# A change to a kernel

A Trainium2 kernel in Tile. Each change is traced through the code before it is run; then its result is given, and at the end why.

## The inputs

From the reference program:

~~~python
kernel_name = 'mk_macaron_d1_jaxref_r4_257eb4'
_drawn_inputs = setup_inputs
def setup_inputs(seed: int=0):
    np.random.seed(seed)
    _w = jnp.asarray
    def _L0_attn_setup():
        import jax, jax.numpy as jnp
        import numpy as np
        MASK_VAL = -1000000000.0
        D_MODEL = 256
        N_HEADS = 16
        key = jax.random.key(seed)
        ks = jax.random.split(key, 7)
        b, n, d = (2, 512, D_MODEL)
        def xavier(k, shape):
            fan_in, fan_out = (shape[1], shape[0])
            lim = float(np.sqrt(6.0 / (fan_in + fan_out)))
            return jax.random.uniform(k, shape, jnp.float32, -lim, lim)
        return {'x': jax.random.normal(ks[0], (b, n, d), jnp.float32), 'Wq': xavier(ks[1], (d, d)), 'bq': jnp.zeros((d,), jnp.float32), 'Wkv': xavier(ks[2], (2 * d, d)), 'bkv': jnp.zeros((2 * d,), jnp.float32), 'Wo': xavier(ks[3], (d, d)), 'bo': jnp.zeros((d,), jnp.float32)}
    _L0_attn_in = _L0_attn_setup()
    def _L0_ffn_setup():
        import jax, jax.numpy as jnp
        import numpy as np
        CAPACITY_FACTOR = 1.25
        key = jax.random.key(seed)
        ks = jax.random.split(key, 6)
        B, S, H, E = (4, 1024, 256, 8)
        scale = 1.0 / np.sqrt(H)
        return {'tokens': jax.random.normal(ks[0], (B, S, H), dtype=jnp.float32), 'gate_w': jax.random.normal(ks[1], (E, H), dtype=jnp.float32) * scale, 'w1': jax.random.normal(ks[2], (E, H, H), dtype=jnp.float32) * scale, 'b1': jax.random.normal(ks[3], (E, H), dtype=jnp.float32) * 0.01, 'w2': jax.random.normal(ks[4], (E, H, H), dtype=jnp.float32) * scale, 'b2': jax.random.normal(ks[5], (E, H), dtype=jnp.float32) * 0.01}
    _L0_ffn_in = _L0_ffn_setup()
    _d = {'L0_attn_x': _L0_attn_in['x'], 'L0_attn_Wq': _L0_attn_in['Wq'], 'L0_attn_bq': _L0_attn_in['bq'], 'L0_attn_Wkv': _L0_attn_in['Wkv'], 'L0_attn_bkv': _L0_attn_in['bkv'], 'L0_attn_Wo': _L0_attn_in['Wo'], 'L0_attn_bo': _L0_attn_in['bo'], 'L0_ffn_gate_w': _L0_ffn_in['gate_w'], 'L0_ffn_w1': _L0_ffn_in['w1'], 'L0_ffn_b1': _L0_ffn_in['b1'], 'L0_ffn_w2': _L0_ffn_in['w2'], 'L0_ffn_b2': _L0_ffn_in['b2']}
    _x0 = _d['L0_attn_x']
    _d['L0_attn_x'] = jax.random.normal(jax.random.fold_in(jax.random.key(seed), 1), (8, 1024, 256), dtype=_x0.dtype)
    del _x0
    return _d
def setup_inputs(seed=0):
    import zlib
    import numpy as np
    out = dict(_drawn_inputs(seed))
    spreads = {'L0_attn_bq': (0.0, 0.8), 'L0_attn_bkv': (0.0, 0.1), 'L0_attn_bo': (0.0, 0.1)}
    factors = {}
    for name, (base, spread) in spreads.items():
        noise = np.random.default_rng([zlib.crc32(name.encode()), seed]).standard_normal(out[name].shape)
        drawn = base * np.exp(spread * noise) if base else spread * noise
        out[name] = jnp.asarray(drawn.astype(out[name].dtype))
    for name, factor in factors.items():
        out[name] = (out[name] * factor).astype(out[name].dtype)
    return out
~~~

## The kernel

This version passes the check below. Parts that the changes do not touch are left out, as marked.

~~~python
from collections import deque
from contextlib import ExitStack
from types import SimpleNamespace
import concourse.bass as bass
import concourse.tile as tile
from concourse import mybir
from concourse.masks import make_causal_mask, make_identity, make_upper_triangular
from concourse._compat import with_exitstack
F32 = mybir.dt.float32
F32R = mybir.dt.float32r
BF16 = mybir.dt.bfloat16
I32 = mybir.dt.int32
AF = mybir.ActivationFunctionType
ALU = mybir.AluOpType
AX = mybir.AxisListType
PSUM = bass.MemoryType.PSUM
DRAM = bass.MemoryType.DRAM
P = 128
EPS = 1e-5
MASK = -1e30
LOWEST = -3e38
TINY = 1.1754943508222875e-38
# ... lines 23 to 39 left out
):
    nc = tc.nc
    B, S, D = x.shape
    E = gate_w.shape[0]
    NTOK = B * S
    NT = NTOK // P
    TB = S // P
    DC = D // P
    NH = 16
    HD = D // NH
    NG = NH // 4
    CAP = int(1.25 * NTOK / E)
    ST = CAP // P
    assert CAP % P == 0 and DC == 2 and D == NH * HD and HD == 16
    QSCALE = HD ** -0.5
    on = SimpleNamespace(tensor=nc.tensor, vector=nc.vector, scalar=nc.scalar, gpsimd=nc.gpsimd, sync=nc.sync)
    NOSYNC = mybir.DependencyInfo(mybir.DependencyClass.NoSync, mybir.DependencyReason.DATA)
    const = ctx.enter_context(tc.tile_pool(name="const", bufs=1))
    xpool = ctx.enter_context(tc.tile_pool(name="xres", bufs=3))
    norm = ctx.enter_context(tc.tile_pool(name="norm", bufs=2))
    route = ctx.enter_context(tc.tile_pool(name="route", bufs=1))
    dram = ctx.enter_context(tc.tile_pool(name="dram", bufs=2, space=DRAM))
    spill = ctx.enter_context(tc.tile_pool(name="spill", bufs=1, space=DRAM))
    def x_tile(b, src, what):
        xb = xpool.tile([P, TB, D], F32, tag="x", name=f"x_{what}{b}")
        nc.sync.dma_start(out=xb, in_=src.rearrange("(j p) d -> p j d", p=P))
        return xb
    banks = {}
    def ffn_banks(stack, what):
        for tag, bufs in (("wide", 2), ("acc", 2), ("mm", 2)):
            banks[tag] = stack.enter_context(tc.tile_pool(name=f"ps_{tag}_{what}", bufs=bufs, space=PSUM))
    def wide(name):
        return banks["wide"].tile([P, 2, 512], F32, tag="wide", name=name)
    def acc(name):
        return banks["acc"].tile([P, 512], F32, tag="acc", name=name)
    def mm(name):
        return banks["mm"].tile([P, 512], F32, tag="mm", name=name)
    ident = const.tile([P, P], F32, name="ident")
    make_identity(nc, ident)
    ones = const.tile([P, P], F32, name="ones")
    nc.gpsimd.memset(ones, 1.0)
    half = const.tile([P, TB], F32, name="half")
    nc.gpsimd.memset(half, -0.5)
    iota_e = const.tile([P, E], F32, name="iota_e")
    nc.gpsimd.iota(iota_e, pattern=[[1, E]], base=0, channel_multiplier=0, allow_small_or_imprecise_dtypes=True)
    eye = const.tile([P, 2, P], BF16, name="eye")
    above = const.tile([P, 2, P], BF16, name="above")
    for t, op, fill in ((eye, ALU.not_equal, 1.0), (above, ALU.is_ge, MASK)):
        nc.gpsimd.memset(t, 0.0)
        for h in range(2):
            for c in range(2):
                part = t[64 * h : 64 * h + 64, c, :]
                nc.gpsimd.affine_select(
                    out=part, in_=part, pattern=[[-1, P]], compare_op=op, fill=fill, base=64 * c, channel_multiplier=1
                )
    takes = []
    for pr in range(2):
        rows = const.tile([P, 1], F32, name=f"rows{pr}")
        nc.gpsimd.memset(rows, 0.0)
        for k in range(2):
            for h in range(2):
                nc.gpsimd.affine_select(
                    out=rows, in_=rows, pattern=[[0, 1]], compare_op=ALU.not_equal, fill=1.0,
                    base=-(64 * h + 2 * pr + k), channel_multiplier=1,
                )
        take_m = const.tile([P, P], F32R, name=f"take{pr}")
        nc.vector.tensor_copy(take_m, rows.to_broadcast([P, P]))
        takes.append(take_m)
    wqT = const.tile([P, DC, D], F32, name="wqT")
    wkT = const.tile([P, DC, D], F32, name="wkT")
    wvT = const.tile([P, DC, D + E], F32, name="wvT")
    woT = const.tile([P, DC, D + E], F32, name="woT")
    gwT = wvT[:, :, D:]
    bqT = const.tile([P, DC], F32, name="bqT")
    bkT = const.tile([P, DC], F32, name="bkT")
    bias_cols = const.tile([P, 2, DC], F32, name="bias_cols")
    gate_sum = const.tile([P, E], F32, name="gate_sum")
    gate_off = const.tile([P, E], F32, name="gate_off")
    bo_all = const.tile([P, D], F32, name="bo_all")
    xw_d = spill.tile([B, S, D], F32, name="xw_d")
    def weights(pool, bank, transpose, matmul):
        def load(src):
            wsb = pool.tile([P, DC, D], F32, tag="wsb", name="wsb", bufs=4)
            nc.scalar.dma_start(out=wsb, in_=src.rearrange("(c p) d -> p c d", p=P))
            return wsb
# ... lines 125 to 128 left out
        gsb = const.tile([E, D], F32, name="gsb")
# ... lines 130 to 133 left out
        def turn(wsb, dst):
            pt = bank("pt_w")
            for kc in range(DC):
                for oc in range(DC):
                    transpose(pt[:, kc * D + oc * P : kc * D + (oc + 1) * P], wsb[:, oc, kc * P : (kc + 1) * P])
            on.scalar.copy(dst, pt.rearrange("p (c d) -> p c d", c=DC))
# ... lines 140 to 167 left out
        wide_b = pool.tile([P, 2, DC, P], F32, tag="wsb", name="wide_b", bufs=4)
        on.vector.tensor_copy(wide_b, bias_cols.unsqueeze(3).to_broadcast([P, 2, DC, P]))
        pt = bank("pt_b")
        for c in range(DC):
# ... lines 172 to 178 left out
    def expert_weights(pool):
        wexp = [pool.tile([P, E, DC, D], F32, name=f"w{k + 1}T") for k in range(2)]
        for e in range(E):
            for src, dst in ((w1, wexp[0]), (w2, wexp[1])):
                wsb = pool.tile([P, DC, D], F32, tag="wsb_e", name="wsb_e", bufs=4)
# ... lines 184 to 194 left out
    def ln_stats(xb, j, st, mv):
        on.vector.bn_stats(st[:, j, :], xb[:, j, :])
        on.vector.bn_aggr(mv[:, j, :], st[:, j, :])
    def ln_tiles(what, kind='n'):
        st = norm.tile([P, TB, 6], F32, tag=f"st{kind}", name=f"st_{what}")
        mv = norm.tile([P, TB, 2], F32, tag=f"mv{kind}", name=f"mv_{what}")
        return st, mv
    def ln_rstd(mv, what, kind='n'):
        n = mv.shape[1]
        ve = norm.tile([P, TB], F32, tag=f"ve{kind}", name=f"ve_{what}")
        on.gpsimd.tensor_scalar(ve[:, :n], mv[:, :, 1], EPS, None, ALU.add)
        rstd = norm.tile([P, TB], F32, tag=f"rstd{kind}", name=f"rstd_{what}")
        on.gpsimd.tensor_tensor(rstd[:, :n], ve[:, :n], half[:, :n], ALU.pow)
        return ve, rstd
    def ln_apply(dst, xb, j, mv, r):
        on.vector.tensor_scalar(dst, xb[:, j, :], mv[:, j, 0:1], r, ALU.subtract, ALU.mult)
    def choose(rp, tag, n, lg):
        def new(name, shape=(P, n, E), dt=F32):
            return rp.tile(list(shape), dt, tag=f"{name}{n}", name=f"{name}_{tag}")
        def over_e(a):
            return a.unsqueeze(2).to_broadcast([P, n, E])
        mx = new("mx", (P, n))
        on.vector.tensor_reduce(mx, lg, AX.X, ALU.max)
# ... lines 218 to 230 left out
        for k in range(2):
# ... lines 232 to 235 left out
            on.vector.scalar_tensor_tensor(
                cand, cand, -100.0, iota_e.unsqueeze(1).to_broadcast([P, n, E]), ALU.mult, ALU.add
            )
            first = new("first", (P, n))
# ... lines 240 to 249 left out
    def run(steps):
        while True:
            try:
                next(steps)
            except StopIteration as done:
                return done.value
    def tally_tile(layer):
        tally = route.tile([P, TB, E], F32, tag=f"tally{layer[0]}", name=f"tally{layer}")
        nc.gpsimd.memset(tally, 0.0)
        return tally
    def any_kept(layer, tally, ps):
        nc.tensor.matmul(
            ps[:, : TB * E], lhsT=ones, rhs=tally.rearrange("p t e -> p (t e)"), start=True, stop=True
        )
        counts = route.tile([P, E], F32, tag="counts", name=f"counts{layer}")
        nc.vector.tensor_reduce(counts, ps[:, : TB * E].rearrange("p (t e) -> p e t", e=E), AX.X, ALU.add)
        nc.vector.tensor_scalar(counts, counts, float(CAP), None, ALU.is_le)
        some = route.tile([P, 1], F32, tag=f"some{layer}", name=f"some{layer}")
        nc.vector.tensor_reduce(some, counts, AX.X, ALU.max)
        return some
    def flag(some, what):
        word = route.tile([P, 1], I32, tag="word", name=f"word_{what}")
        nc.vector.tensor_copy(word, some)
        return nc.values_load(word[0:1, 0:1], min_val=0, max_val=1)
    def routing(layer, logits, wts, slots, idx):
        with tc.tile_pool(name=f"rt{layer}", bufs=1) as rp:
            def new(name, shape=(P, NT, E), dt=F32, bufs=None):
                return rp.tile(list(shape), dt, tag=name, name=f"{name}_{layer}", bufs=bufs)
            def over_t(a):
                return a.unsqueeze(1).to_broadcast([P, NT, E])
            prob, ohs, both = run(choose(rp, f"r{layer}", NT, logits))
            before = new("before", (P, P))
            make_upper_triangular(nc, before, val=1.0, diag=False)
            def iota(name, n, step=1, channel=0):
                t = new(name, (P, n))
                nc.gpsimd.iota(
                    t, pattern=[[step, n]], base=0, channel_multiplier=channel, allow_small_or_imprecise_dtypes=True
                )
                return t
# ... lines 289 to 338 left out
            nc.vector.tensor_tensor(
                mt, both.rearrange("p t e -> p e t"), tok.unsqueeze(1).to_broadcast([P, E, NT]), ALU.mult
            )
            pslot = wide(f"pslot{layer}")
            by_hi = pslot[:ST].rearrange("a h (e l) -> a (h e) l", l=P)
            TC = 8
            for e in range(E):
                oh_hi = new("oh_hi", (P, NT, ST), bufs=2)
                nc.vector.tensor_tensor(
                    oh_hi,
                    hi[:, e, :].unsqueeze(2).to_broadcast([P, NT, ST]),
                    iota_a.unsqueeze(1).to_broadcast([P, NT, ST]),
                    ALU.is_equal,
                )
                nc.gpsimd.tensor_tensor(
                    oh_hi, oh_hi, mt[:, e, :].unsqueeze(2).to_broadcast([P, NT, ST]), ALU.mult
                )
                for t0 in range(0, NT, TC):
                    oh_lo = new("oh_lo", (P, TC, P), bufs=3)
                    nc.vector.tensor_tensor(
                        oh_lo,
                        lo[:, e, t0 : t0 + TC].unsqueeze(2).to_broadcast([P, TC, P]),
                        iota_p.unsqueeze(1).to_broadcast([P, TC, P]),
                        ALU.is_equal,
                    )
# ... lines 364 to 378 left out
    def experts(layer, w1T, w2T, b1T, xn_d, y_d, idx):
        with tc.tile_pool(name=f"ex{layer}", bufs=2) as ep:
            b2_all = ep.tile([P, E, D], F32, name=f"b2_all{layer}", bufs=1)
            nc.sync.dma_start(
                out=b2_all.rearrange("p e d -> p (e d)"),
                in_=b2.rearrange("e d -> (e d)").partition_broadcast(P),
            )
            for e in range(E):
                for s0 in range(0, ST, 4):
                    n = min(4, ST - s0)
                    w = n * P
                    tag = f"{layer}_{e}_{s0}"
                    xgT = ep.tile([P, DC, 512], F32, tag="xgT", name=f"xgT{tag}")
                    for j in range(0, n, 2):
                        pt = mm(f"ptx{tag}_{j}")
                        for i in range(2):
                            s = s0 + j + i
                            xg = ep.tile([P, D], F32, tag="xg", name=f"xg{layer}_{e}_{s}", bufs=8)
                            nc.gpsimd.indirect_dma_start(
# ... lines 398 to 413 left out
                    hT = ep.tile([P, DC, 512], F32, tag="hT", name=f"hT{tag}")
# ... lines 415 to 424 left out
                    ysb = ep.tile([P, 4, D], F32, tag="ysb", name=f"ysb{tag}")
                    for j in range(0, n, 2):
# ... lines 427 to 436 left out
                        nc.vector.tensor_tensor(
                            ysb[:, j : j + 2, :],
                            py.rearrange("p (i d) -> p i d", i=2),
                            b2_all[:, e : e + 1, :].to_broadcast([P, 2, D]),
                            ALU.add,
                        )
                    r0 = e * CAP + s0 * P
                    nc.sync.dma_start(
                        out=y_d[r0 : r0 + w, :].rearrange("(j p) d -> p j d", p=P), in_=ysb[:, :n, :]
                    )
    def gather_rows(what, t, pool, y_d, slots):
        rows = []
        for k in range(2):
            yg = pool.tile([P, D], F32, tag="yg", name=f"yg{what}_{t}_{k}", bufs=6)
# ... lines 451 to 456 left out
            )
            rows.append(yg)
        return rows
    def add_rows(rows, t, xj, wts):
        for k in range(2):
            nc.vector.scalar_tensor_tensor(xj, rows[k], wts[k][:, t : t + 1], xj, ALU.mult, ALU.add)
    def feed_forward(layer, logits, src, dst):
        stack = ExitStack()
        with stack:
            ffn_banks(stack, f"ffn{layer}")
            wpool = stack.enter_context(tc.tile_pool(name=f"wexp{layer}", bufs=1))
            wts = [wpool.tile([P, NT], F32, name=f"wt{k}_{layer}") for k in range(2)]
            slots = [wpool.tile([P, NT], I32, name=f"slot{k}_{layer}") for k in range(2)]
            idx = wpool.tile([P, E * ST], I32, name=f"idx_{layer}")
            xn_d = dram.tile([NTOK, D], F32, tag="xn_d", name=f"xn_d{layer}")
            y_d = dram.tile([E * CAP, D], F32, tag="y_d", name=f"y_d{layer}")
            wexp = expert_weights(wpool)
            b1sb = wpool.tile([E, D], F32, name="b1sb")
            nc.scalar.dma_start(out=b1sb, in_=b1)
            b1T = wpool.tile([P, DC, E], F32, name="b1T")
# ... lines 477 to 480 left out
            for b in range(B):
# ... lines 482 to 486 left out
                for j in range(TB):
                    xn = norm.tile([P, D], F32, tag="xn", name=f"xn_n{layer}_{b}_{j}", bufs=4)
                    ln_apply(xn, xb, j, mv, rstd[:, j : j + 1])
                    t = b * TB + j
                    nc.sync.dma_start(out=xn_d[t * P : (t + 1) * P, :], in_=xn)
            routing(layer, logits, wts, slots, idx)
            experts(layer, wexp[0], wexp[1], b1T, xn_d, y_d, idx)
            for b in range(B):
                xb = x_tile(b, src[b], f"z{layer}")
                for j in range(TB):
                    t = b * TB + j
                    add_rows(gather_rows(f"z{layer}", t, wpool, y_d, slots), t, xb[:, j, :], wts)
                nc.sync.dma_start(out=dst[b].rearrange("(j p) d -> p j d", p=P), in_=xb)
    def attention(run_no, src, dst, gate0, logits, tally):
        NU = B * NG
        VW = HD + 1
        FILLS = 3
        stack = ExitStack()
        with stack:
            ps_pair = stack.enter_context(tc.tile_pool(name=f"ps_pair{run_no}", bufs=3, space=PSUM))
            ps_sum = stack.enter_context(tc.tile_pool(name=f"ps_sum{run_no}", bufs=1, space=PSUM))
            ps_bank = stack.enter_context(tc.tile_pool(name=f"ps_bank{run_no}", bufs=1, space=PSUM))
            fixed = stack.enter_context(tc.tile_pool(name=f"fixed{run_no}", bufs=1))
            ap = stack.enter_context(tc.tile_pool(name=f"attn{run_no}", bufs=2))
            ap_route = stack.enter_context(tc.tile_pool(name=f"attn_route{run_no}", bufs=1))
            passing = stack.enter_context(tc.tile_pool(name=f"passing{run_no}", bufs=2, space=DRAM))
            last = {}
            class Lane:
                def __init__(self, engine, what):
                    self.engine, self.what = engine, what
                def __getattr__(self, op):
                    call = getattr(self.engine, op)
                    def pinned(*args, **kwargs):
                        i = call(*args, **kwargs)
                        if self.what in last:
                            tc.add_manual_dep(i.ins, last[self.what], NOSYNC, reason="the source's order")
                        last[self.what] = i.ins.name
                        return i
                    return pinned
            for what in ("tensor", "vector", "scalar", "gpsimd", "sync"):
                setattr(on, what, Lane(getattr(nc, what), what))
            def pair(name):
                return ps_pair.tile([P, 2, 512], F32, tag="pair", name=name)
            def bank(name):
                return ps_bank.tile([P, 512], F32, tag="bank", name=name)
            def matmul(out, lhsT, rhs, start=True, stop=True):
                on.tensor.matmul(out, lhsT=lhsT, rhs=rhs, start=start, stop=stop)
            def transpose(out, in_, n=P):
                on.tensor.transpose(out, in_, ident[:n, :n])
            def product(out, lhsT, rhs, start=True, stop=True):
                for r in range(0, P, 32):
                    matmul(out[r : r + 32], lhsT[:, r : r + 32], rhs, start, stop)
            xbs, xnTs, xns, lns, bases, ons = {}, {}, {}, {}, {}, {}
            sums_d, parts_d, invs = {}, {}, {}
            qks = [fixed.tile([P, 2, 2, S], F32R, name=f"qk{run_no}_{k}") for k in range(3)]
            negs = [[fixed.tile([P, 512], F32R, name=f"neg{run_no}_{k}_{hf}") for hf in range(2)] for k in range(2)]
            vaugs = [fixed.tile([P, TB, NH * VW + 32 - VW], F32, name=f"vaug{run_no}_{k}") for k in range(2)]
            def read(b, parts=1):
                xbs[b] = xpool.tile([P, TB, D], F32, tag="x", name=f"x_a{run_no}_{b}")
                n = TB // parts
                for j in range(0, TB, n):
                    on.sync.dma_start(
                        out=xbs[b][:, j : j + n], in_=src[b, j * P : (j + n) * P].rearrange("(j p) d -> p j d", p=P)
                    )
            def normed(b, jj):
                mv, ve, rstd = lns[b]
                for j in (2 * jj, 2 * jj + 1):
                    xn = xns[b, j] = norm.tile([P, D], F32, tag="xn", name=f"xn_a{b}_{j}", bufs=4)
                    on.gpsimd.tensor_scalar(
                        xn, xbs[b][:, j, :], mv[:, j, 0:1], rstd[:, j : j + 1], ALU.subtract, ALU.mult
                    )
                if b:
                    biased(b, jj)
            def biased(b, jj):
                part = xbs[b][:, 2 * jj : 2 * jj + 2, :]
                on.gpsimd.tensor_tensor(part, part, bo_all.unsqueeze(1).to_broadcast([P, 2, D]), ALU.add)
            def biased_late(b):
                for jj in range(TB // 2):
                    biased(b, jj)
                    yield
            def prepare(b):
                st, mv = ln_tiles(f"a{b}", "a")
                for j in range(TB):
                    ln_stats(xbs[b], j, st, mv)
                    yield
                lns[b] = (mv,) + ln_rstd(mv, f"a{b}", "a")
                yield
                normed(b, 0)
                yield
                normed(b, 1)
                yield
            def enter(b):
                xnT = xnTs[b] = ap.tile([P, DC, S], F32, tag="xnT", name=f"xnT{b}", bufs=1)
                for jj in range(TB // 2):
                    pt = bank(f"pta{b}_{jj}")
                    for i in range(2):
                        xn = xns.pop((b, 2 * jj + i))
                        for c in range(DC):
                            o = (c * 2 + i) * P
                            if b:
                                product(pt[:, o : o + P], xn[:, c * P : (c + 1) * P], ident)
                            else:
                                transpose(pt[:, o : o + P], xn[:, c * P : (c + 1) * P])
                    on.scalar.copy(
                        xnT[:, :, 2 * jj * P : (2 * jj + 2) * P], pt.rearrange("p (c w) -> p c w", c=DC)
                    )
                    if jj + 2 < TB // 2:
                        normed(b, jj + 2)
                    yield
            def project(b, gp):
                xnT = xnTs[b]
                parts = parts_d[b, gp] = passing.tile([2, 8, 2, HD, S], F32, tag=f"parts{gp}", name=f"parts{b}_{gp}")
                for s0 in range(0, S, 512):
                    for t, (wT, bT, scale) in enumerate(((wqT, bqT, QSCALE), (wkT, bkT, 1.0))):
                        pq = bank(f"pq{b}_{gp}_{s0}_{t}")
                        for o in (0, 256):
                            for c in range(DC):
                                product(
                                    pq[:, o : o + 256],
                                    wT[:, c, gp * P : (gp + 1) * P],
                                    xnT[:, c, s0 + o : s0 + o + 256],
                                    start=(c == 0),
                                    stop=(c == DC - 1),
                                )
                                if (c, o) != (DC - 1, 256):
                                    yield
                        whole = ap.tile([P, 512], F32, tag="whole", name=f"whole{b}_{gp}_{s0}_{t}")
                        high = ap.tile([P, 512], F32R, tag="high", name=f"high{b}_{gp}_{s0}_{t}", bufs=3)
                        low = ap.tile([P, 512], F32R, tag="low", name=f"low{b}_{gp}_{s0}_{t}", bufs=3)
                        on.scalar.activation(whole, pq, AF.Identity, bias=bT[:, gp : gp + 1], scale=scale)
                        on.scalar.copy(high, whole)
                        on.gpsimd.tensor_tensor(low.bitcast(F32), whole, high.bitcast(F32), ALU.subtract)
                        for c, part in enumerate((high, low)):
                            on.sync.dma_start(out=parts[t, :, c, :, s0 : s0 + 512], in_=part.bitcast(F32))
                        yield
            def fetch(u, s0=0, w=S):
                b, g = divmod(u, NG)
                gp, k = divmod(g, 2)
                cols = slice(s0, s0 + w)
                for pr in range(2):
                    for h in range(2):
                        rows = qks[u % 3][64 * h : 64 * h + 64].bitcast(F32)
                        q, k_ = (parts_d[b, gp][t, 4 * k + 2 * pr + h] for t in range(2))
                        on.sync.dma_start(
                            out=rows[:, 0, pr, cols],
                            in_=q.rearrange("c d s -> (c d) s")[:, cols].unsqueeze(0).to_broadcast([2, 2 * HD, w]),
                        )
                        yield 3
                        for c in range(2):
                            on.sync.dma_start(
                                out=rows[32 * c : 32 * c + 32, 1, pr, cols],
                                in_=k_[c][:, cols].unsqueeze(0).to_broadcast([2, HD, w]),
                            )
                            yield 2
            def values_of(b):
                xb, xnT = xbs[b], xnTs[b]
                lg = (
                    gate0[0][:, b * TB : (b + 1) * TB, :]
                    if gate0 is not None
                    else ap_route.tile([P, TB, E], F32, tag="lg", name=f"lg{b}")
                )
                for j in range(TB):
                    pv = bank(f"pv{b}_{j}")
                    for c in range(DC):
                        product(
                            pv[:, : D + E],
                            xnT[:, c, j * P : (j + 1) * P],
                            wvT[:, c, :],
                            start=(c == 0),
                            stop=(c == DC - 1),
                        )
                        if c + 1 < DC:
                            yield
                    on.scalar.copy(
                        vaugs[b % 2][:, j, : NH * VW].rearrange("p (h r) -> p h r", r=VW)[:, :, :HD],
                        pv[:, :D].rearrange("p (h r) -> p h r", r=HD),
                    )
                    on.scalar.copy(lg[:, j, :], pv[:, D : D + E])
                    yield
                mv, ve, rstd = lns.pop(b)
                base = bases[b] = ap_route.tile([P, TB, E], F32, tag="base", name=f"base{b}", bufs=3)
                scaled = ap_route.tile([P, TB, E], F32, tag="scaled", name=f"scaled{b}")
                def over_e(a):
                    return a.unsqueeze(2).to_broadcast([P, TB, E])
                def over_t(a):
                    return a.unsqueeze(1).to_broadcast([P, TB, E])
                std = norm.tile([P, TB], F32, tag="std", name=f"std{b}")
                on.gpsimd.tensor_tensor(std, ve, rstd, ALU.mult)
                on.gpsimd.tensor_tensor(base, over_e(mv[:, :, 0]), over_t(gate_sum), ALU.mult)
                on.gpsimd.tensor_tensor(scaled, lg, over_e(std), ALU.mult)
                on.gpsimd.tensor_tensor(base, base, scaled, ALU.add)
                on.gpsimd.tensor_tensor(base, base, over_t(gate_off), ALU.add)
            def gate_first(b):
                if gate0 is not None:
                    lg = gate0[0][:, b * TB : (b + 1) * TB, :]
                    both = (yield from choose(ap_route, f"f{b}", TB, lg))[2]
                    on.vector.tensor_tensor(gate0[1], gate0[1], both, ALU.add)
            def m_steps(u):
                q, k = qks[u % 3][:, 0], qks[u % 3][:, 1]
                mxs = {}
                def fill(ib, j0, pr):
                    hf, i = divmod(ib, 4)
                    w = min(512, (ib + 1) * P - j0)
                    last_part = j0 + w == (ib + 1) * P
                    sm = pair(f"sm{u}_{ib}_{j0}_{pr}")
                    for h in range(2):
                        r = 64 * h
                        matmul(
                            sm[:, h, :w],
                            q[r : r + 64, pr, ib * P : (ib + 1) * P],
                            k[r : r + 64, pr, j0 : j0 + w],
                            start=True,
                            stop=not last_part,
# ... lines 700 to 711 left out
                    if hf not in mxs:
                        mxs[hf] = ap.tile([P, 2, 2, 2, 4], F32, tag="mx", name=f"mx{u}_{hf}", bufs=3)
                    on.vector.tensor_reduce(mxs[hf][:, j0 // 512, :, pr, i], sm[:, :, :w], AX.X, ALU.max)
                todo = [(ib, 0) for ib in (3, 2, 1, 0)]
                todo += [(ib, 0) for ib in (4, 5, 6, 7)] + [(ib, 512) for ib in (7, 6, 5, 4)]
                steps = [lambda ib=ib, j0=j0, pr=pr: fill(ib, j0, pr) for ib, j0 in todo for pr in range(2)]
                def settle(hf):
                    mx = mxs[hf]
                    if hf:
                        on.vector.tensor_tensor(mx[:, 0], mx[:, 0], mx[:, 1], ALU.max)
                    neg = ap.tile([P, 2, 2, 2, 4], F32R, tag="mneg", name=f"mneg{u}_{hf}")
                    high, low = neg[:, :, :, 0, :], neg[:, :, :, 1, :]
                    on.vector.tensor_scalar(high, mx[:, 0], -1.0, None, ALU.mult)
                    on.vector.scalar_tensor_tensor(
                        low.bitcast(F32), mx[:, 0], -1.0, high.bitcast(F32), ALU.mult, ALU.subtract
                    )
                    side = ap.tile([P, 32], F32, tag="mside", name=f"mside{u}_{hf}")
                    on.vector.transpose(side, neg.bitcast(F32).rearrange("p a b c d -> p (a b c d)"))
                    rows = passing.tile([8, 512], F32, tag="rows", name=f"rows{u}_{hf}")
                    on.sync.dma_start(out=rows.rearrange("c (i s q) -> s c i q", i=4, s=4), in_=side)
                    yield 6
                    for h in range(2):
                        on.sync.dma_start(
                            out=negs[u % 2][hf][64 * h : 64 * h + 4].bitcast(F32), in_=rows[4 * h : 4 * h + 4]
                        )
                return steps, settle
            owed = deque()
            count = [0]
            def e_steps(u):
                b, g = divmod(u, NG)
                q, k = qks[u % 3][:, 0], qks[u % 3][:, 1]
                pav = {}
                def fill(hf, jb, pr, pTs):
                    off = max(0, jb - 4 * hf) * P
                    w = 512 - off
                    sc = pair(f"sc{u}_{hf}_{jb}_{pr}")
                    q0 = hf * 512 + off
                    for h in range(2):
                        r = 64 * h
                        matmul(
                            sc[:, h, :w],
                            k[r : r + 64, pr, jb * P : (jb + 1) * P],
                            q[r : r + 64, pr, q0 : q0 + w],
                            start=True,
                            stop=False,
                        )
                    for h in range(2):
                        r = 64 * h
                        matmul(
                            sc[:, h, :w],
                            takes[pr][r : r + 64, :],
                            negs[u % 2][hf][r : r + 64, off:],
                            start=False,
                            stop=True,
                        )
                    pT = pTs[pr] = ap.tile([P, 2, 512], F32, tag="pT", name=f"pT{u}_{hf}_{jb}_{pr}", bufs=6)
                    on.scalar.activation(pT[:, :, :w], sc[:, :, :w], AF.Exp)
                    if jb >= 4 * hf:
# ... lines 770 to 777 left out
                        )
                    if pr == 1:
                        cuts = [(0, w)] if w <= 256 or jb == 0 else [(0, w // 2), (w // 2, w)]
                        for n, cut in enumerate(cuts):
                            end = n + 1 == len(cuts)
                            owed.append((count[0] + (5 if jb >= 4 * hf else 3), lambda cut=cut, end=end: values(hf, jb, pTs, cut, end)))
                def values(hf, jb, pTs, cut, whole):
                    if hf not in pav:
                        pav[hf] = ps_sum.tile([P, 512], F32, tag="sum", name=f"pav{u}_{hf}")
                    off = max(0, jb - 4 * hf) * P
                    for h in range(4):
                        r = 32 * h
                        v0 = (4 * g + h) * VW
                        matmul(
                            pav[hf][r : r + 32, off + cut[0] : off + cut[1]],
                            vaugs[b % 2][:, jb, v0 : v0 + 32],
                            pTs[h // 2][:, h % 2, cut[0] : cut[1]],
                            start=(jb == 0),
                            stop=(jb == 4 * hf + 3),
                        )
                    if jb == 4 * hf + 3 and whole:
                        if g == 0 and hf == 0:
                            sums_d[b] = passing.tile([NH, 32, S], F32, tag="sums", name=f"sums{b}")
                        att = ap.tile([P, 512], F32, tag="att", name=f"att{u}_{hf}")
                        on.scalar.copy(att, pav.pop(hf))
                        on.sync.dma_start(
                            out=sums_d[b].rearrange("h r s -> (h r) s")[g * P : (g + 1) * P, hf * 512 : hf * 512 + 512],
                            in_=att,
                        )
                steps = []
                for hf in range(2):
                    for jb in range(4 * hf + 4):
                        pTs = {}
                        for pr in range(2):
                            steps.append(lambda hf=hf, jb=jb, pr=pr, pTs=pTs: fill(hf, jb, pr, pTs))
                return steps
            def divide(b, gp, hf):
                if b not in ons:
                    ons[b] = ap.tile([P, DC, S], F32, tag="on", name=f"on{b}", bufs=1)
                s = slice(512 * hf, 512 * hf + 512)
                heads = sums_d[b][8 * gp : 8 * gp + 8, :, s]
                row = ons[b][:, gp, s]
                few = ap.tile([P, 32], F32, tag="few", name=f"few{b}_{gp}_{hf}")
                on.sync.dma_start(out=few, in_=heads[:, HD, :].rearrange("h (k s) -> h k s", s=32))
                on.sync.dma_start(out=row, in_=heads[:, :HD])
                yield 10
                on.vector.reciprocal(few, few)
                yield 2
                inv = passing.tile([8, 512], F32, tag="inv", name=f"inv{b}_{gp}_{hf}")
                on.sync.dma_start(out=inv.rearrange("h (k s) -> h k s", s=32), in_=few)
                yield 6
                rs = ap.tile([P, 512], F32, tag="rs", name=f"rs{b}_{gp}_{hf}")
                on.sync.dma_start(out=rs, in_=inv.unsqueeze(1).to_broadcast([8, HD, 512]))
                yield 10
                on.gpsimd.tensor_tensor(row, row, rs, ALU.mult)
                yield 1
            def in_gaps(steps):
                for lag in steps:
                    for _ in range((lag + 1) // 2):
                        yield
            gate_lns = {}
            def leave(b, tiles=range(TB)):
                xb = xbs[b]
                if b not in gate_lns:
                    gate_lns[b] = ln_tiles(f"g{b}", "g")
                st, mv = gate_lns[b]
                lg = logits[:, b * TB : (b + 1) * TB, :]
                for j in tiles:
                    px = bank(f"px{b}_{j}")
                    for c in range(DC):
                        product(
                            px[:, : D + E],
                            ons[b][:, c, j * P : (j + 1) * P],
                            woT[:, c, :],
                            start=(c == 0),
                            stop=(c == DC - 1),
                        )
                        if c + 1 < DC:
                            yield
                    on.vector.tensor_tensor(xb[:, j, :], px[:, :D], xb[:, j, :], ALU.add)
                    on.vector.tensor_tensor(lg[:, j, :], px[:, D : D + E], bases[b][:, j, :], ALU.add)
                    ln_stats(xb, j, st, mv)
                    if j + 1 == TB // 2:
                        on.sync.dma_start(
                            out=dst[b, : S // 2].rearrange("(j p) d -> p j d", p=P), in_=xb[:, : TB // 2]
                        )
                    if j + 1 == TB:
                        on.sync.dma_start(
                            out=dst[b, S // 2 :].rearrange("(j p) d -> p j d", p=P), in_=xb[:, TB // 2 :]
                        )
                        xbs.pop(b)
                        bases.pop(b)
                        ons.pop(b)
                    yield
            def regate(b):
                st, mv = gate_lns.pop(b)
                ve, rstd = ln_rstd(mv, f"g{b}", "g")
                yield
                lg = logits[:, b * TB : (b + 1) * TB, :]
                mean = ap_route.tile([P, TB, E], F32, tag="scaled", name=f"mean{b}")
                on.gpsimd.tensor_tensor(
                    mean,
                    mv[:, :, 0].unsqueeze(2).to_broadcast([P, TB, E]),
                    gate_sum.unsqueeze(1).to_broadcast([P, TB, E]),
                    ALU.mult,
                )
                on.gpsimd.tensor_tensor(lg, lg, mean, ALU.subtract)
                on.gpsimd.tensor_tensor(lg, lg, rstd.unsqueeze(2).to_broadcast([P, TB, E]), ALU.mult)
                yield
                yield
                both = (yield from choose(ap_route, f"g{b}", TB, lg))[2]
                on.vector.tensor_tensor(tally, tally, both, ALU.add)
            def drain(work):
                for _ in work:
                    pass
            def take(works):
                while works:
                    try:
                        next(works[0])
                        return
                    except StopIteration:
                        works.popleft()
            read(0, 2)
            turning = weights(ap, bank, transpose, matmul) if gate0 is not None else iter(())
            next(turning, None)
            next(turning, None)
# ... lines 904 to 924 left out
            def gap(rate):
                n = 0
                most = 2 if len(owed) > 2 else 1
                while owed and n < most and owed[0][0] <= count[0]:
                    owed.popleft()[1]()
                    n += 1
                behind[0] += rate
                while behind[0] >= 1:
                    take(work)
                    behind[0] -= 1
            def start(steps, lag=0):
                timed.append([count[0] + lag, steps])
            def due():
                for entry in list(timed):
                    while entry[0] <= count[0]:
                        lag = next(entry[1], None)
                        if lag is None:
                            timed.remove(entry)
                            break
                        entry[0] = count[0] + lag
            settle = None
            for u in range(-1, NU):
                b, g = divmod(u, NG)
                rate, every = 17 / 16, FILLS
                if u < 0:
                    rate, every = 39 / 12, 2
                elif g == 0:
                    if b + 1 < B:
                        work += [enter(b + 1), project(b + 1, 0)]
                        if b:
                            work.append(leave(b - 1))
                        work += [project(b + 1, 1), values_of(b + 1)]
                    if b:
                        start(divide(b - 1, 1, 0), 4)
                        start(divide(b - 1, 1, 1), 8)
                    side.append(gate_first(b))
                elif g == 1 and b + 1 == B:
                    work.append(leave(b - 1))
                elif g == 3:
                    if b:
                        side.append(regate(b - 1))
                    start(divide(b, 0, 0), 8)
                    start(divide(b, 0, 1), 20)
                    if b + 2 < B:
                        read(b + 2)
                        side.append(prepare(b + 2))
                    if b + 1 == B:
                        work += [iter([None] * 8), in_gaps(divide(b, 1, 0)), leave(b, range(4))]
                if settle is not None:
                    start(settle(1))
                if u >= 0 and u + 2 < NU:
                    start(fetch(u + 2), 4)
                ms, settle = m_steps(u + 1) if u + 1 < NU else (None, None)
                es = e_steps(u) if u >= 0 else None
                if u + 1 == NU:
                    every = 2
                for k in range(24):
                    if k == 8 and settle is not None:
                        start(settle(0))
                    for steps in (es, ms):
                        if steps is None:
                            continue
                        due()
                        steps[k]()
                        count[0] += 1
                        if count[0] % every == 0:
                            gap(rate)
                    if k % 2 or u < 0 or g in (0, 3):
                        take(side)
                if g == NG - 1:
                    while work and u + 1 < NU:
                        drain(work.popleft())
                    while side:
                        drain(side.popleft())
            while owed:
                owed.popleft()[1]()
            for entry in timed:
                drain(entry[1])
            while work:
                drain(work.popleft())
            drain(divide(B - 1, 1, 1))
            drain(leave(B - 1, range(4, TB)))
            drain(regate(B - 1))
            for what in ("tensor", "vector", "scalar", "gpsimd", "sync"):
                setattr(on, what, getattr(nc, what))
    logits = [route.tile([P, NT, E], F32, name=f"logits{k}") for k in range(2)]
    tallies = [tally_tile("0"), tally_tile("1")]
    attention(0, x, out, (logits[0], tallies[0]), logits[1], tallies[1])
    def kept_at_all(layer, tally):
        with ExitStack() as stack:
            ffn_banks(stack, f"count{layer}")
            return any_kept(layer, tally, acc(f"cnt{layer}"))
    somes = [kept_at_all(f"{k}", tallies[k]) for k in range(2)]
    either = route.tile([P, 1], F32, name="either")
# ... lines 1019 to 1027 left out
_INS = [
# ... lines 1029 to 1041 left out
def kernel(**inputs):
# ... lines 1043 to 1049 left out
    for name in _INS:
        a = _np.ascontiguousarray(inputs[name])
        arrays[f"in_{name}_dram"] = a
        args.append(
            nc.dram_tensor(f"in_{name}_dram", a.shape, _mybir.dt.from_np(a.dtype), kind="ExternalInput").ap()
        )
    shape = arrays["in_L0_attn_x_dram"].shape
    args.append(nc.dram_tensor("out_0_dram", shape, F32, kind="ExternalOutput").ap())
# ... lines 1058 to 1062 left out
~~~

## The check

Each version is built for the chip and then run in the instruction-level simulator with its race detector on. The run must end, and the outputs must be finite and agree with the reference within bounds. A version can fail by a data race, a semaphore race, a deadlock, NaN or inf, wrong values, a read of memory that it has not written, or a refusal by the build. The simulator fills memory that was never written with NaN and refuses most reads of bytes that still belong to an earlier tile. Tile gives a tile its slot at its first write; tiles of one tag take their slots in the order in which the code first writes them, while other ready work may be reordered; a deadlock over slots is found when the kernel is built.

## Change 1, to the kernel above

~~~diff
--- before.py
+++ after.py
@@ -595,7 +595,7 @@
                     yield
             def project(b, gp):
                 xnT = xnTs[b]
-                parts = parts_d[b, gp] = passing.tile([2, 8, 2, HD, S], F32, tag=f"parts{gp}", name=f"parts{b}_{gp}")
+                parts = parts_d[b, gp] = passing.tile([2, 8, 4, HD, S], F32, tag=f"parts{gp}", name=f"parts{b}_{gp}")
                 for s0 in range(0, S, 512):
                     for t, (wT, bT, scale) in enumerate(((wqT, bqT, QSCALE), (wkT, bkT, 1.0))):
                         pq = bank(f"pq{b}_{gp}_{s0}_{t}")
@@ -616,28 +616,21 @@
                         on.scalar.activation(whole, pq, AF.Identity, bias=bT[:, gp : gp + 1], scale=scale)
                         on.scalar.copy(high, whole)
                         on.gpsimd.tensor_tensor(low.bitcast(F32), whole, high.bitcast(F32), ALU.subtract)
-                        for c, part in enumerate((high, low)):
+                        for c in range(4):
+                            part = (high, low)[c // 2 if t else c % 2]
                             on.sync.dma_start(out=parts[t, :, c, :, s0 : s0 + 512], in_=part.bitcast(F32))
                         yield
             def fetch(u, s0=0, w=S):
                 b, g = divmod(u, NG)
                 gp, k = divmod(g, 2)
-                cols = slice(s0, s0 + w)
                 for pr in range(2):
-                    for h in range(2):
-                        rows = qks[u % 3][64 * h : 64 * h + 64].bitcast(F32)
-                        q, k_ = (parts_d[b, gp][t, 4 * k + 2 * pr + h] for t in range(2))
+                    for t in range(2):
+                        h = 4 * k + 2 * pr
                         on.sync.dma_start(
-                            out=rows[:, 0, pr, cols],
-                            in_=q.rearrange("c d s -> (c d) s")[:, cols].unsqueeze(0).to_broadcast([2, 2 * HD, w]),
-                        )
-                        yield 3
-                        for c in range(2):
-                            on.sync.dma_start(
-                                out=rows[32 * c : 32 * c + 32, 1, pr, cols],
-                                in_=k_[c][:, cols].unsqueeze(0).to_broadcast([2, HD, w]),
-                            )
-                            yield 2
+                            out=qks[u % 3][:, t, pr, s0 : s0 + w].bitcast(F32),
+                            in_=parts_d[b, gp][t, h : h + 2].rearrange("h c d s -> (h c d) s")[:, s0 : s0 + w],
+                        )
+                        yield 8
             def values_of(b):
                 xb, xnT = xbs[b], xnTs[b]
                 lg = (
@@ -820,15 +813,15 @@
                 few = ap.tile([P, 32], F32, tag="few", name=f"few{b}_{gp}_{hf}")
                 on.sync.dma_start(out=few, in_=heads[:, HD, :].rearrange("h (k s) -> h k s", s=32))
                 on.sync.dma_start(out=row, in_=heads[:, :HD])
-                yield 10
+                yield 14
                 on.vector.reciprocal(few, few)
                 yield 2
                 inv = passing.tile([8, 512], F32, tag="inv", name=f"inv{b}_{gp}_{hf}")
                 on.sync.dma_start(out=inv.rearrange("h (k s) -> h k s", s=32), in_=few)
-                yield 6
+                yield 8
                 rs = ap.tile([P, 512], F32, tag="rs", name=f"rs{b}_{gp}_{hf}")
                 on.sync.dma_start(out=rs, in_=inv.unsqueeze(1).to_broadcast([8, HD, 512]))
-                yield 10
+                yield 16
                 on.gpsimd.tensor_tensor(row, row, rs, ALU.mult)
                 yield 1
             def in_gaps(steps):
~~~

### Trace

1. The diff, in order.
 - `parts` in `project`: `[2, 8, 2, HD, S]` becomes `[2, 8, 4, HD, S]`, DRAM pool `passing`, tags `parts0` and `parts1`.
 - The store loop in `project`: two `on.sync` DMAs become four, with `part` chosen by `c // 2 if t else c % 2`.
 - `fetch`: twelve DMAs of 64 or 32 partitions become four of 128 partitions into `qks[u % 3]`. Yields of 3, 2, 2 become 8.
 - `divide`: the yields 10, 2, 6, 10, 1 become 14, 2, 8, 16, 1. Tags `few`, `rs` (pool `ap`) and `inv` (pool `passing`) live longer.

2. Does the copy order in `parts` give the rows that the matmuls had? The old q rows of one head came from `(c d)` broadcast twice: high, low, high, low in blocks of 16. The new `t=0` gives `c % 2` = 0,1,0,1, the same. The old k rows put `k_[0]` twice in rows 0-31 and `k_[1]` twice in 32-63: high, high, low, low. The new `t=1` gives `c // 2` = 0,0,1,1, the same. This closes.

3. Are the new fetch shapes right? `parts_d[b, gp][t, h : h + 2]` is [2, 4, 16, 1024]. The strides are 65536, 16384 and 1024 elements, so `(h c d)` merges into 128 rows. Row 64h'+16c+d matches partition 64h'+16c+d. The destination `[:, t, pr, s0 : s0 + w]` is [128, w], with partitions in dim 0 only, as the Trainium skill's SBUF page requires. Head numbers: h = 4k+2pr, then h+1, as before. This closes.

4. Is all of `parts` written before it is read? The stores cover c = 0..3 for both t and both s0. `fetch(u + 2)` first needs batch b+1 at g=2 of batch b. Work advances 17 takes per unit (16 gaps at 17/16). `enter` yields 4 times and `project` 16 times, 20 in all, so `project(b+1, 0)` is finished during g=1. `project(b+1, 1)` ends by the drain at g=3. The yields in `project` did not change. One `parts` tile is 4 MiB in DRAM; no total can be formed against a DRAM limit.

5. Does `fetch` still end before its consumer? Started at lag 4, its DMAs now fall at counts 4, 12, 20, 28 of a 48-count unit. The last one used to be at 30. `m_steps(u+2)` begins in the next unit. The slot overwritten, `(u+2) % 3`, belonged to unit u-1, whose `e_steps` are already issued. The calls for the first units are in lines 904 to 924, which are left out.

6. Can `leave` read `ons` before the division? In a middle batch, `divide(b - 1, 1, 1)` starts at C+8 of g=0. It goes reciprocal C+22, `inv` C+24, `rs` C+32, multiply C+48. That last one is run by the first `due()` of g=1. `leave(b-1)` appended at g=1 (when b+1 = B) is first taken in the gap at C+51, and otherwise it waits behind 20 takes. The multiply is issued first, with three counts to spare. This closes.

7. Do the slots of `few` and `rs` suffice in a middle batch? `few` and `rs` have two each. Relative to g=3 start, `few` is live from its DMA to the `inv` store: 8–24, 20–36, 52–68, 56–72. At most two are live at once. `inv` lives 24–32, 36–44, 68–76, 72–80. `rs` lives 32–48, 44–60, 76–92, 80–96. None needs a third. This closes for middle batches.

8. What of the last unit, u = NU-1 = 31, b = 7, g = 3? There `ms` is None, so only 24 counts pass and `due()` runs at C..C+23. Three divides are opened:
 - A = `divide(7, 0, 0)`, timed at C+8.
 - D2 = `divide(7, 0, 1)`, timed at C+20.
 - W = `in_gaps(divide(b, 1, 0))`, in `work` behind `iter([None] * 8)`.
 `leave(6)` (16 takes, appended at g=1) is gone by then, so `work` starts with the eight Nones. `every = 2` gives gap n at C+2n and n·17/16 takes. The ninth take comes at the latest at gap 9 (9.56), C+18, and it issues W's `few` DMA.

9. Follow the sync lane with the new yields.
 - C+8: A writes `few`, first slot.
 - C+18: W writes `few`, second slot.
 - C+20: D2 writes `few`, a third tile, so it needs a release of A's or W's.
 - A: reciprocal at C+22 (8+14), `on.sync.dma_start(out=inv..., in_=few)` at C+24. The unit's last `due()` is at C+23, so this store comes only in `for entry in timed: drain(entry[1])`.
 - W: 14 becomes 7 gap yields, and only 12 takes occur in the unit, so its `inv` store comes in the later drain of `work`.
 Both releasing reads are therefore issued on `on.sync` after D2's `few` write.

10. Is that order binding, or could the scheduler move A's `inv` store ahead? `Lane.pinned` calls `tc.add_manual_dep(i.ins, last[self.what], NOSYNC, ...)` for every op on `sync`, so each must follow the previous one. A's `inv` store must follow D2's `few` DMA. D2's `few` DMA needs a slot of tag `few` (`ap`, `bufs=2`). That slot is freed only after A's or W's `inv` store. The cycle is closed.

11. Does the same count pass with the old numbers? A: 8+10 = 18 for the reciprocal, +2 = C+20 for its `inv` store. D2 is also due at C+20, but A was appended to `timed` first and `due()` goes through `list(timed)` in order. A's `inv` store thus preceded D2's `few` write, and the slot could be freed. The old spacing fitted with nothing to spare, and 14 in place of 10 breaks it.

12. Remaining order at the tail: `leave(b, range(4))` stands behind W in `work`, and the timed divides drain before `work`, so values would have been right. This does not matter once slots lock.

13. Weighing: layout, fetch and the middle batches hold. The certain fault is the third `few` tile in the last unit, with both releases pinned behind its own first write on the sync lane. It does not depend on timing, and a slot deadlock is found when the kernel is built, before any value exists. The forecast is a deadlock over tag `few`.

Verdict before the run: it deadlocks (chance of passing: 4 in 100).

### Result

The version deadlocked.

~~~text
DeadlockException: Deadlock detected!
Tile few7_0_1_19582 (needed by I-19583, InstDMACopy from kernel.py::520) is waiting for a slot of tag 'few' of pool 'attn0' (bufs=2); all of that tag's slots are held by few7_0_0_19448, few7_1_0_19563.
If the tiles on a line above must be live at the same time, raise bufs= for their tag or give some of them another tag.
  line 1051, in kernel: with _tile.TileContext(nc) as tc:
~~~

## Trying a fix

Steps 8 to 10 found this fault. D2 is `few7_0_1`, whose DMA at kernel.py::520 waits, and A and W are the holders `few7_0_0` and `few7_1_0` of `attn0`, bufs=2. A repair can place D2's first write behind A's `inv` store, as step 11's old spacing did.

~~~diff
--- before.py
+++ after.py
@@ -958,5 +958,5 @@
                         side.append(regate(b - 1))
                     start(divide(b, 0, 0), 8)
-                    start(divide(b, 0, 1), 20)
+                    start(divide(b, 0, 1), 24)
                     if b + 2 < B:
                         read(b + 2)
~~~

In the last unit `due()` stops at C+23, so D2 opens only in the tail drain, after A has finished and freed its slot; W keeps the other. In middle batches `few` then lives 24–40 and `rs` 48–64, within two slots, and the multiply at 64 precedes `leave`. No SBUF is added. What remains is the left-out calls of `fetch` in lines 904 to 924 and a fault the deadlock may have hidden. Chance of passing: 85 in 100.

The patched version passed the check.

The patched version passed, so the slot cycle is gone and no second fault stood behind it in this check; it was not run on a chip. The patch cures the fault and keeps every edit of the change. It gives up four counts in each middle batch, and in the last unit the early loads of D2, which now wait for the tail drain. Lag 24 clears the last `due()` at C+23 by one count.

## Why change 1 failed

With two slots, a third tile's first write needs an earlier tile's release. The rule is from the code and the message. `Lane.pinned` fixes the order of the sync lane, so the release has to be issued before that write. Before the change, the first divide's `inv` store shared its count with the third write, and `due()` served that divide first.

On a chip. The build stops while the instructions are being ordered, so no program exists and nothing reaches a chip.

The trace in hindsight. Steps 8 to 10 decided it, and they hold; step 11 correctly explains why the old yields passed. Step 8 gives C+18 as the latest count. Step 9's plain C+18 assumes that `behind[0]` enters the unit below one half, since from one half up the ninth take falls at C+16, and its first value is in left-out lines; the message confirms that the gap divide's tile was held. Step 5 leaves the first units' calls to left-out lines. The failed build did not settle the doubts on `parts`, `fetch` and the `leave` order, but the patched version keeps those edits and passed the check.

To carry over. When yields inside a hand-scheduled generator are lengthened, recount the live tiles of each tag it holds in the shortest unit and where a second work list opens the same generator. On a pinned lane, check that a releasing instruction is issued before the write that needs the slot.
